# A change to a kernel

A Trainium2 kernel in Tile. Each change is traced through the code before it is run; then its result is given, and at the end why.

## The inputs

The reference program's inputs, by name, type and shape:

~~~text
x: float32 [4, 64, 64, 128]
L0_conv_cv1_w: float32 [64, 64]
L0_conv_cv1_g: float32 [64]
L0_conv_cv1_b: float32 [64]
L0_conv_in_proj_w: float32 [256, 64]
L0_conv_dw_w: float32 [3, 3, 1, 128]
L0_conv_dw_b: float32 [128]
L0_conv_x_proj_w: float32 [4, 36, 128]
L0_conv_dt_w: float32 [4, 128, 4]
L0_conv_dt_b: float32 [4, 128]
L0_conv_A_logs: float32 [512, 16]
L0_conv_Ds: float32 [512]
L0_conv_ln_g: float32 [128]
L0_conv_ln_b: float32 [128]
L0_conv_out_proj_w: float32 [64, 128]
L0_conv_cv2_w: float32 [64, 64]
L0_conv_cv2_g: float32 [64]
L0_conv_cv2_b: float32 [64]
L0_conv_bn0_g: float32 [64]
L0_conv_bn0_b: float32 [64]
L0_conv_c1_w: float32 [3, 3, 64, 64]
L0_conv_c1_b: float32 [64]
L0_conv_bn1_g: float32 [64]
L0_conv_bn1_b: float32 [64]
L0_conv_c2_w: float32 [3, 3, 64, 64]
L0_conv_c2_b: float32 [64]
L0_conv_bn2_g: float32 [64]
L0_conv_bn2_b: float32 [64]
L0_conv_c3_w: float32 [64, 64]
L0_conv_c3_b: float32 [64]
L0_conv_cv_w: float32 [64, 64]
L0_conv_cv_g: float32 [64]
L0_conv_cv_b: float32 [64]
L0_conv_cv3_w: float32 [128, 128]
L0_conv_cv3_g: float32 [128]
L0_conv_cv3_b: float32 [128]
L1_conv_ln1_w: float32 [128]
L1_conv_ln1_b: float32 [128]
L1_conv_in_proj_w: float32 [128, 512]
L1_conv_conv_w: float32 [256, 1, 3, 3]
L1_conv_conv_b: float32 [256]
L1_conv_x_proj_w: float32 [4, 40, 256]
L1_conv_dt_w: float32 [4, 256, 8]
L1_conv_dt_b: float32 [4, 256]
L1_conv_A_log: float32 [1024, 16]
L1_conv_Ds: float32 [1024]
L1_conv_onorm_w: float32 [256]
L1_conv_onorm_b: float32 [256]
L1_conv_out_proj_w: float32 [256, 128]
L1_conv_ln2_w: float32 [128]
L1_conv_ln2_b: float32 [128]
L1_conv_fc1_w: float32 [128, 512]
L1_conv_fc1_b: float32 [512]
L1_conv_fc2_w: float32 [512, 128]
L1_conv_fc2_b: float32 [128]
L2_conv_ln1_w: float32 [128]
L2_conv_ln1_b: float32 [128]
L2_conv_ln2_w: float32 [128]
L2_conv_ln2_b: float32 [128]
L2_conv_rel_pos: float32 [9, 8]
L2_conv_d_w1: float32 [392, 128]
L2_conv_d_b1: float32 [128]
L2_conv_d_w2: float32 [128, 1]
L2_conv_d_b2: float32 [1]
L2_conv_r_w1: float32 [392, 128]
L2_conv_r_b1: float32 [128]
L2_conv_r_w2: float32 [128, 1]
L2_conv_r_b2: float32 [1]
L2_conv_v_w: float32 [128, 128]
L2_conv_v_b: float32 [128]
L2_conv_o_w: float32 [128, 128]
L2_conv_o_b: float32 [128]
L2_conv_eml_gamma: float32 [1]
L2_conv_eml_lam: float32 [1]
L2_conv_eml_bias: float32 [1]
L3_conv_qkv_w: float32 [128, 384]
L3_conv_qkv_b: float32 [384]
L3_conv_proj_w: float32 [128, 128]
L3_conv_proj_b: float32 [128]
L3_conv_rpb: float32 [4, 13, 13]
L3_conv_g1_w: float32 [128, 64]
L3_conv_g1_b: float32 [64]
L3_conv_g2_w: float32 [64, 1]
L3_conv_g2_b: float32 [1]
~~~

## The kernel

This version passes the check below. Parts that the changes do not touch are left out, as marked.

~~~python
from contextlib import ExitStack
import numpy as np
import concourse.bass as bass
import concourse.tile as tile
from concourse import mybir
from concourse.masks import make_identity
F32 = mybir.dt.float32
BF16 = mybir.dt.bfloat16
AF = mybir.ActivationFunctionType
ALU = mybir.AluOpType
AX = mybir.AxisListType
PSUM = bass.MemoryType.PSUM
DRAM = bass.MemoryType.DRAM
P = 128
H = 64
HW = 64
L = HW * HW
T = 512
NCH = L // T
ROWS = T // HW
NS = 16
ND = 4
NG = 16
TS = 1024
HALVES = TS // T
NSTEP = L // TS
# ... lines 27 to 30 left out
def image(t):
    return t.rearrange("p (r w) -> p r w", w=HW)
def chunk(c):
    return slice(c * T, (c + 1) * T)
class Consts:
    def __init__(self, tc, pool, d_gather, d_spread):
        nc = tc.nc
        gather = pool.tile([P, 56], F32, name="gather")
        nc.sync.dma_start(out=gather, in_=d_gather)
        self.gather = [gather[:, 24 - 8 * jj : 56 - 8 * jj] for jj in range(4)]
        self.spread = pool.tile([96, 4, P], BF16, name="spread")
        with tc.tile_pool(name="spread32", bufs=1) as tmp:
            spread = tmp.tile([96, 4, P], F32, name="spread32")
            nc.sync.dma_start(out=spread, in_=d_spread)
            nc.vector.tensor_copy(self.spread, spread)
        self.ident = pool.tile([P, P], F32, name="ident")
        make_identity(nc, self.ident)
        self.ones128 = pool.tile([P, P], F32, name="ones128")
        nc.vector.memset(self.ones128, 1.0 / 128.0)
        self.cen128 = pool.tile([P, P], F32, name="cen128")
        nc.vector.tensor_sub(self.cen128, self.ident, self.ones128)
        self.cen256 = pool.tile([P, P], F32, name="cen256")
        self.neg256 = pool.tile([P, P], F32, name="neg256")
        nc.vector.memset(self.neg256, -1.0 / 256.0)
        nc.vector.tensor_add(self.cen256, self.ident, self.neg256)
        self.eps = pool.tile([P, 1], F32, name="eps")
        nc.vector.memset(self.eps, EPS)
class Counted:
    def __init__(self, engine, plan, kind):
        self.engine, self.plan, self.kind = engine, plan, kind
    def __getattr__(self, name):
        call = getattr(self.engine, name)
        kind = self.kind
        def counted(*args, **kw):
            out = kw.get("out", args[0] if args else None)
            if kind == "PE":
                lhs, rhs = args[1:3]
                us = (4.0e-3 if rhs.dtype == F32 else 1.0e-3) * columns(rhs) * columns(lhs) / P
            elif kind == "ACT":
                us = 1.3 if name == "preload_act_table_set" else 0.2 + 0.85e-3 * columns(out)
                if kw.get("func", args[2] if len(args) > 2 else None) in (AF.Silu, AF.Gelu):
                    us += 1.3
            else:
                us = (1.0e-3 if name.startswith("tensor_scalar") else 2.3e-3) * columns(out)
            self.plan.enter(kind, us)
            return call(*args, **kw)
# ... lines 77 to 83 stand in the diff
FOUR_LANDING = 12.0
ROWS_LANDING = 14.0
class Plan:
    def __init__(self, nc):
        self.nc = nc
# ... lines 89 to 94 stand in the diff
        self.vector, self.sync = nc.vector, nc.sync
    def enter(self, kind, us):
# ... lines 97 to 103 stand in the diff
        else:
            issue()
    def flush(self, *chains):
        posted, self.posted, held = self.posted, [], set()
        for chain, due, issue in posted:
            if chain in chains or due <= self.now and chain not in held:
                issue()
# ... lines 111 to 117 stand in the diff
        at["PE"] = max(at["PE"], self.now) + 1.1
# ... lines 119 to 130 stand in the diff
            kind = "ACT" if what == "TAB" else what
            start = max(plan.at[kind], self.ready)
            if start + USUAL[what] > plan.now + UNIT + SLACK[kind] + more:
                return False
# ... lines 135 to 145 stand in the diff
            self.next, landed = self.next
            self.ready = max(self.ready, landed)
        return True
class ScanWeights:
    def __init__(self, tc, pool, layer, d_xp, d_dtw, d_av):
        nc = tc.nc
        self.layer, self.nct, self.rank = layer, TILES[layer], RANKS[layer]
        nct, rank = self.nct, self.rank
        self.nc, self.pool, self.d_xp, self.d_dtw = nc, pool, d_xp, d_dtw
        n = ND * nct * NG
        av = pool.tile([P, n + 2 * ND * nct], F32, name=f"av{layer}")
        nc.sync.dma_start(out=av, in_=d_av)
        self.a = av[:, 0:n]
        nc.scalar.activation(self.a, self.a, AF.Exp)
        nc.vector.tensor_scalar_mul(self.a, self.a, -1.0)
        self.dtb = av[:, n : n + ND * nct].rearrange("p (k t) -> p k t", k=ND)
        ds = av[:, n + ND * nct :].rearrange("p (t k) -> p t k", t=nct)
        self.dsum = pool.tile([P, nct], F32, name=f"dsum{layer}")
        nc.vector.reduce_sum(self.dsum, ds, axis=AX.X)
    def load(self):
        nct, most = self.nct, max(TILES)
        tile = self.pool.tile([P, most * ND * (H + P)], F32, name="xpdt", tag="xpdt", bufs=1)
        self.xp = tile[:, 0 : nct * ND * H].rearrange("p (t k h) -> p t k h", t=nct, k=ND)
        at = most * ND * H
        self.dtw = tile[:, at : at + ND * nct * P].rearrange("p (k c) -> p k c", k=ND)
        self.nc.sync.dma_start(out=self.xp, in_=self.d_xp)
        for i in range(HALVES):
            self.nc.sync.dma_start(out=self.dtw[i * H : i * H + self.rank], in_=self.d_dtw)
class Task:
    def __init__(self, W, b, ct, first, xcd, yd):
        self.W, self.b, self.ct, self.xcd, self.yd = W, b, ct, xcd, yd
        self.first = first
        self.x_done = False
        self.xc, self.xdd, self.prepared, self.states, self.y = [], {}, {}, {}, None
        self.steps = [
            (k, c) for k in range(ND) for c in (reversed(range(NSTEP)) if k >= 2 else range(NSTEP))
        ]
NU = ND * NSTEP * NG
AHEAD = 22
class Scans:
    def __init__(self, tc, C, pool, psum, dram, tasks, plan):
        self.tc, self.nc, self.C, self.plan = tc, tc.nc, C, plan
        self.pool, self.psum, self.dram, self.tasks = pool, psum, dram, tasks
        self.live, self.later = {}, []
    @staticmethod
    def half(i):
        return slice(i * T, (i + 1) * T)
    @staticmethod
    def view(t, k, c, part, parts):
        n = TS // parts
        at = c * TS + part * n
        if k % 2 == 0:
            return image(t[:, at : at + n])
        return t.rearrange("p (h w) -> p w h", w=HW)[:, at // HW : (at + n) // HW, :]
# ... lines 200 to 206 stand in the diff
            return
        self.plan.flush("side")
        t.xc = [self.pool.tile([P, L], F32, name=f"xc{i}", tag=f"xc{i}", bufs=1) for i in range(t.W.nct)]
        for c in range(NSTEP):
            for i, xc in enumerate(t.xc):
                cols = slice(c * TS, (c + 1) * TS)
                self.nc.sync.dma_start(out=xc[:, cols], in_=t.xcd[i][:, cols])
                yield
    def prepare(self, t, step):
        nc, W, half, post = self.plan, t.W, self.half, self.plan.post
        begin = self.plan.now
        k, c = t.steps[step]
        R = W.rank
        rows = R + 2 * NS
        xd = self.tile("xd", 1, shape=(P, T))
        if t.first is None:
            xdd = t.xdd[step] = self.dram.tile(
                [rows, TS], F32, name="xdd", tag=f"xdd{W.layer}", bufs=(4, 2 * len(t.steps))[W.layer]
            )
            ps = self.bank()
            for ti in range(W.nct):
                for i in range(HALVES):
                    nc.tensor.matmul(
                        image(ps[i * H : (i + 1) * H, :]),
                        W.xp[:, ti, k, :],
                        self.view(t.xc[ti], k, c, i, HALVES),
                        start=ti == 0,
                        stop=ti == W.nct - 1,
                    )
                yield "PE" if ti + 1 < W.nct else "ACT"
            nc.scalar.copy(xd, ps)
            def store_xd():
                for i in range(HALVES):
                    nc.sync.dma_start(out=xdd[:, half(i)], in_=xd[i * H : i * H + rows, :])
            post("prep", store_xd)
            ready = max(self.plan.done, self.plan.now) + LANDING
            yield "PE"
        else:
            xdd, ready = t.first.xdd[step], begin
            for i in range(HALVES):
                nc.sync.dma_start(out=xd[i * H : i * H + R, :], in_=xdd[0:R, half(i)])
# ... lines 248 to 254 stand in the diff
            post("rep", lambda i=i: repeat(i), max(begin + free * UNIT, ready))
        bias = W.dtb[:, k, t.ct : t.ct + 1]
        delta, low = self.tile("delta", 1), self.tile("low", 1)
        for i in range(HALVES):
            ps = self.bank()
            nc.tensor.matmul(
                ps,
                W.dtw[i * H : i * H + R, k, t.ct * P : (t.ct + 1) * P],
                xd[i * H : i * H + R, :],
                start=True,
                stop=True,
            )
            yield "ACT"
            nc.scalar.activation(low[:, half(i)], ps, AF.Abs, bias=bias)
            nc.scalar.activation(delta[:, half(i)], ps, AF.Relu, bias=bias)
            yield "PE" if i + 1 < HALVES else "ACT"
# ... lines 271 to 276 left out
        parts = self.tile("parts", 1, shape=(P, 3, TS), dtype=BF16)
        nc.scalar.copy(parts[:, 0, :], delta)
        nc.gpsimd.tensor_mul(image(low), image(delta), self.view(t.xc[t.ct], k, c, 0, 1))
        yield "POOL"
        t.x_done = step == len(t.steps) - 1
        dud = out["du"] = self.dram.tile([P, TS], F32, name="dud", tag="dud", bufs=3)
        post("prep", lambda: nc.sync.dma_start(out=dud, in_=low))
        nc.gpsimd.tensor_sub(delta, delta, parts[:, 0, :])
        yield "ACT"
        nc.scalar.copy(parts[:, 1, :], delta)
        yield "POOL"
        nc.gpsimd.tensor_sub(parts[:, 2, :], delta, parts[:, 1, :])
        def own(part, j):
            if j == part == 0:
                out["delta"] = self.tile("dp", 2, shape=(96, 4, TS), dtype=BF16)
            nc.sync.dma_start(
                out=out["delta"][32 * part : 32 * part + 32, j, :], in_=parts[32 * j : 32 * j + 32, part, :]
            )
        for i in range(12):
            j, part = divmod(i, 3)
            post("rep", lambda part=part, j=j: own(part, j), begin + (9 + 0.7 * i) * UNIT)
        yield ""
# ... lines 299 to 305 stand in the diff
        t, step, jj, j, g = self.unit(u)
        if g == 0:
            self.plan.flush("prep")
        dud = t.prepared[step]["du"]
        dub = self.live["dub", u] = self.tile("dub", 5)
        src = bass.AP(dud.tensor, dud.offset + 8 * g * TS, [[0, NS], [TS, 8], [1, TS]])
# ... lines 312 to 318 stand in the diff
        dp = t.prepared[step]["delta"]
        da = self.live["da", u] = self.psum.tile([P, TS], F32, name="da", tag="da", bufs=2)
        for i in range(HALVES):
            cols = self.half(i)
            self.nc.tensor.matmul(da[:, cols], self.C.spread[:, jj, :], dp[:, j, cols], start=True, stop=True)
        at = (t.steps[step][0] * t.W.nct + t.ct) * NG + g
        self.nc.scalar.activation(da, da, AF.Exp, scale=t.W.a[:, at : at + 1])
# ... lines 326 to 389 stand in the diff
        first.W.load()
        for _ in self.fetch(first):
            pass
# ... lines 393 to 415 stand in the diff
                    pass
                self.plan.flush("prep", "rep")
            if rest == 0 and 0 < ahead < total // NG:
                n, step = divmod(ahead, NU // NG)
                if step == 0 and self.tasks[n].W is not self.tasks[n - 1].W:
                    self.tasks[n].W.load()
                if step == 0 and fetched < n:
# ... lines 423 to 429 stand in the diff
            next(fetch, None)
            while (pieces.count < rest - 1 or pieces.fits()) and pieces.step():
                pass
            if u >= 0:
                n, i = divmod(u, NU)
                if self.later:
                    self.later.pop(0)()
# ... lines 437 to 443 stand in the diff
class Side:
    def __init__(self, tc, C, pool, psum, dram, x_in, d0, d1, plan):
        self.tc, self.nc, self.C = tc, plan, C
        self.storing, self.free = set(), {}
        self.pool, self.psum, self.dram = pool, psum, dram
        nc = self.nc
        self.fold = self.tile("fold", shape=(P, 32))
        nc.vector.tensor_copy(self.fold, C.ident[:, 0:32])
        for i in range(1, 4):
            nc.vector.tensor_add(self.fold, self.fold, C.ident[:, 32 * i : 32 * i + 32])
        self.x0 = x_in
        nb = x_in.shape[0]
        self.x1 = dram.tile([nb, P, L], F32, name="x1")
        self.x2 = dram.tile([nb, P, L], F32, name="x2")
        self.d0a, self.d0b, d_v0 = d0
        self.v0 = self.tile("v0", tag="v0", shape=(P, d_v0.shape[1]))
        nc.sync.dma_start(out=self.v0, in_=d_v0)
        d_wa, d_wb, d_v1 = d1
        self.v1 = self.tile("v1", tag="v1", shape=(P, d_v1.shape[1]))
# ... lines 463 to 467 left out
        self.cb = self.tile("cb", shape=(P, 2))
# ... lines 469 to 478 left out
        self.bias1 = self.tile("bias1", tag="bias1", shape=(P, 8))
        self.w1a = dram.tile([P, 512], F32, name="w1a")
        self.w1b = dram.tile([P, 1280], F32, name="w1b")
        ps = self.bank()
# ... lines 483 to 488 left out
        ps = self.bank()
# ... lines 490 to 497 left out
        self.xcd, self.yd = {}, {}
        for b in range(nb):
            for layer in range(2):
                for ct in range(TILES[layer]):
                    key = layer, b, ct
                    self.xcd[key] = dram.tile([P, L], F32, name=f"xcd{layer}{b}{ct}")
                    self.yd[key] = dram.tile([P, L], F32, name=f"yd{layer}{b}{ct}")
                    self.xid[key] = dram.tile([P, L], F32, name=f"xid{layer}{b}{ct}")
                    self.szd[key] = dram.tile([P, L], F32, name=f"szd{layer}{b}{ct}")
            self.catd[b] = dram.tile([H, L], F32, name=f"catd{b}")
            self.ld[b] = [dram.tile([H, L], F32, name=f"ld{b}{i}") for i in range(2)]
    def tile(self, name, tag=None, shape=(P, T), bufs=1):
        if (tag or name) in self.storing:
# ... lines 511 to 516 stand in the diff
        if self.nc.running:
            self.free[tag] = max(self.nc.done, self.nc.now) + LANDING
        self.nc.post("side", lambda: self.nc.sync.dma_start(out=out, in_=in_))
    def flush(self):
        self.nc.flush("side")
        self.storing.clear()
    def when(self, hint, tag):
        return hint, self.free.get(tag, 0.0)
    def weights(self, src):
        self.flush()
        wt = self.tile("wts", shape=(P, 1280))[:, 0 : src.shape[1]]
        self.nc.sync.dma_start(out=wt, in_=src)
        return wt
    def act(self, out, in_, func, **kw):
        self.nc.scalar.activation(out, in_, func, **kw)
        if self.nc.running:
            self.nc.scalar.preload_act_table_set("natural_log_exp_and_others")
    def fetch(self, name, src):
        t = self.tile(name, bufs=2)
        self.nc.sync.dma_start(out=t, in_=src)
        self.landed = self.nc.now + LANDING
        return t
    @staticmethod
    def across(d, row, rows, c):
        return bass.AP(d.tensor, d.offset + row * L + c * T, [[T, P // rows], [L, rows], [1, T]])
    def tap(self, ps, lhs, pad, row, dx, **kw):
        out, at = slice(max(1 - dx, 0), min(HW + 1 - dx, HW)), slice(max(dx - 1, 0), min(HW - 1 + dx, HW))
        self.nc.tensor.matmul(image(ps)[:, :, out], lhs, pad[:, row : row + ROWS, at], **kw)
    def rows(self, pad, part, src, first, count):
        nc = self.nc
        a, b = max(first, 0), min(first + count, HW)
        if a > first:
            nc.gpsimd.memset(pad[part, 0 : a - first, :], 0.0)
        if b < first + count:
            nc.gpsimd.memset(pad[part, b - first : count, :], 0.0)
        nc.sync.dma_start(out=pad[part, a - first : b - first, :], in_=image(src)[:, a:b, :])
    def halves(self, load):
        tiles = []
        def start(n):
            pad = self.tile("pad", shape=(P, HW // 2 + 2, HW), bufs=2)
            load(pad, n)
            tiles.append((pad, self.nc.now + ROWS_LANDING))
        start(0)
        return tiles, start
    def depthwise(self, w, bias, src, dst):
# ... lines 562 to 565 left out
        nc.gpsimd.tensor_mul(
            diag,
            self.fold[0 : 3 * n].unsqueeze(1).to_broadcast([3 * n, 12, n]),
            w[0 : 3 * n].unsqueeze(2).to_broadcast([3 * n, 12, n]),
        )
        def load(pad, m):
            i, half = divmod(m, 2)
            for dy in range(3):
                self.rows(pad, slice(dy * n, (dy + 1) * n), src[i * n : (i + 1) * n], half * HW // 2 + dy - 1, HW // 2)
        tiles, start = self.halves(load)
        for m in range(8):
            i, half = divmod(m, 2)
            pad, landed = tiles.pop()
            yield "PE", landed
            ps = self.bank()
            for dx in (1, 0, 2):
                for j in range(4):
                    self.tap(
                        ps[j * n : (j + 1) * n, :], diag[:, 3 * i + dx, :], pad[0 : 3 * n], j * ROWS,
# ... lines 585 to 588 left out
                yield "PE" if dx != 2 else self.when("TAB", "o")
            o = self.tile("o")
            self.act(o, ps, AF.Silu, bias=bias[:, i : i + 1])
            self.store("o", self.across(dst, i * n, n, 4 * half), o)
    def conv(self, w, src):
        lo, hi = slice(0, H), slice(H, P)
        yield "SP"
        self.flush()
        def load(pad, half):
            self.rows(pad, hi, src, half * HW // 2 - 1, HW // 2 + 2)
            self.rows(pad, lo, src, half * HW // 2, HW // 2)
        tiles, start = self.halves(load)
        for c in range(0, NCH, 2):
            if c % 4 == 0:
                pad, landed = tiles.pop()
# ... lines 604 to 606 left out
            ps = self.bank()
            for t, (dy, dx) in enumerate(((0, 1), (0, 0), (0, 2), (2, 0), (2, 1), (2, 2))):
                part = hi if dy else slice(0, P)
                for j, half in enumerate((lo, hi)):
                    row = (c % 4 + j) * ROWS + dy
                    self.tap(ps[half, :], w[part, dx + 3 * (dy > 0), :], pad[part], row, dx, start=t == 0, stop=t == 5)
                yield "PE" if t < 5 else "ACT"
            yield c, ps
    def centered(self, xs, i):
        C, ps = self.C, self.bank()
        if len(xs) == 1:
            self.nc.tensor.matmul(ps, C.cen128, xs[0], start=True, stop=True)
        else:
            for n, x in enumerate(xs):
                self.nc.tensor.matmul(ps, C.cen256 if n == i else C.neg256, x, start=n == 0, stop=n == 1)
        return ps
    def norm(self, xs, out, then):
        nc, C = self.nc, self.C
        ds, sqs = [], []
        for i in range(len(xs)):
# ... lines 627 to 629 left out
            nc.scalar.copy(d, ps)
            ds.append(d)
            if len(xs) == 1:
                sq = self.tile("sq")
                nc.scalar.activation(sq, ps, AF.Square)
                sqs.append(sq)
# ... lines 636 to 641 left out
        ps = self.bank()
# ... lines 643 to 648 left out
        nc.scalar.activation(rs, ps, AF.Ln, bias=C.eps, scale=1.0 / len(xs))
# ... lines 650 to 786 left out
        for ct in range(2):
            yield from self.depthwise(self.dww1[:, ct, :], self.dwb1[:, ct, :], self.xid[1, b, ct], self.xcd[1, b, ct])
    def post1(self, b, chunks=range(NCH), wt=None):
# ... lines 790 to 793 left out
        def start(c):
            big = self.tile("big", shape=(P, 4, T))
            for ct in range(2):
                nc.sync.dma_start(out=big[:, ct, :], in_=self.yd[1, b, ct][:, chunk(c)])
            for ct in range(2):
                nc.sync.dma_start(out=big[:, 2 + ct, :], in_=self.szd[1, b, ct][:, chunk(c)])
# ... lines 800 to 803 left out
        for c in chunks:
            ns = []
            yield from self.norm(ys, ns, "ACT")
            x = self.fetch("x", self.x1[b, :, chunk(c)])
            for ct, n in enumerate(ns):
                nc.scalar.activation(n, n, AF.Identity, scale=self.onw[:, ct : ct + 1], bias=self.onb[:, ct : ct + 1])
                yield "POOL"
                nc.gpsimd.tensor_mul(n, n, szs[ct])
                yield "ACT" if ct == 0 else "PE"
            ps = self.bank()
            for ct, n in enumerate(ns):
                nc.tensor.matmul(ps, outp[:, ct, :], n, start=ct == 0, stop=ct == 1)
            yield "ACT"
            x2 = self.tile("x2")
            nc.scalar.copy(x2, ps)
# ... lines 819 to 825 left out
            for m in range(4):
                ps = self.bank()
# ... lines 828 to 830 left out
                yield "PE" if m < 3 else "TAB"
            self.act(hid, hid, AF.Gelu)
            yield "PE"
            ps = self.bank()
# ... lines 835 to 845 left out
class Aside(Side):
    def __init__(self, side, n, spans, bank):
        self.__dict__.update(side.__dict__)
        self.storing, self.free = set(), {}
        parts = [span[:, i * T : (i + 1) * T] for span in spans for i in range(NCH)]
        big, parts = n * NCH // 2, parts[NCH:]
        self.big = spans[0][:, big * T : (big + 4) * T].rearrange("p (i t) -> p i t", i=4)
        self.parts, self.turn, self.own_bank = dict(), 0, bank
        names = ("d0", "d1", "sq", "x2", "o", "x", "x'")
        for i, name in enumerate(names):
            self.parts[name] = parts[n * len(names) + i]
    def tile(self, name, tag=None, shape=(P, T), bufs=1):
        tag = tag or name
        if tag == "big":
            return self.big
        if bufs == 2:
            self.turn += 1
            tag += "'" * (self.turn % 2)
        return self.parts[tag]
    def bank(self):
# ... lines 866 to 868 left out
def order(nb):
    scans = [(layer, b) for layer in range(2) for b in range(nb)]
    side = [("pre0", b, None, (0, b)) for b in range(1, nb)]
    for b in range(nb):
        side += [("convs", b, None, None), ("post0", b, (0, b), None), ("pre1", b, (0, b), (1, b))]
    side += [("post1", b, (1, b), None) for b in range(nb - 1)]
    at = {which: n for n, which in enumerate(scans)}
    side = [(name, b, at.get(after, -1), at.get(before, len(scans))) for name, b, after, before in side]
    return scans, side
def scan_layers(tc, C, nb, x_in, d0, s0, d1, s1, out):
    nc = tc.nc
    with ExitStack() as es:
        pool = es.enter_context(tc.tile_pool(name="scan", bufs=1))
        side_pool = es.enter_context(tc.tile_pool(name="side", bufs=1))
        psum = es.enter_context(tc.tile_pool(name="psum", bufs=1, space=PSUM))
        dram = es.enter_context(tc.tile_pool(name="dram", bufs=1, space=DRAM))
        Ws = [ScanWeights(tc, pool, i, *d) for i, d in enumerate((s0, s1))]
        plan = Plan(nc)
        side = Side(tc, C, side_pool, psum, dram, x_in, d0, d1, plan)
        side.x2 = out
        groups, work = order(nb)
        tasks, group = [], []
        for n, (layer, b) in enumerate(groups):
            first = None
            for ct in range(TILES[layer]):
                xcd = [side.xcd[layer, b, i] for i in range(TILES[layer])]
                t = Task(Ws[layer], b, ct, first, xcd, side.yd[layer, b, ct])
                first = first or t
                tasks.append(t)
                group.append(n)
        scans = Scans(tc, C, pool, psum, dram, tasks, plan)
        last = {g: group.index(g) * NU - AHEAD - NG - 1 for g in range(1, len(groups))}
        last[len(groups)] = NU * len(tasks) - 16
        lane, current, credit = None, None, 0.0
        def between(n, i):
            nonlocal lane, current, credit
            u = n * NU + i
            done = group[n] - (1 if i >= 8 or n and group[n - 1] == group[n] else 2)
            left, rate = -(lane.count if lane else 0), 0.0
            for name, b, after, before in ([current] if lane else []) + work:
                left += PIECES[name]
                rate = max(rate, left / max(last[before] - 8 - u, 1))
            credit = min(max(credit, 0.0) + max(rate, PACE), 50.0)
            while lane or work:
                if not lane:
# ... lines 914 to 920 stand in the diff
                if not lane.step():
                    lane = None
                credit -= 1.0
        with tc.manual_schedule():
            for _ in side.pre0(0):
                pass
            nc.scalar.preload_act_table_set("natural_log_exp_and_others")
            scans.run(between)
            plan.flush("side")
            plan.running = False
            spans = [pool.tile([P, L], F32, name=name, tag=name, bufs=1) for name in ("xc0", "xc1", "y")]
# ... lines 932 to 938 stand in the diff
                lanes = [lane for lane in lanes if next(lane, None) is not None]
NB = 9
PW = HW + 2
HR = HW // 2 + 2
class Edges:
    def __init__(self, tc, C, es, nb, x_in, x_out, d_w, d_rel, d_v):
        self.nc, self.C, self.x_in, self.x_out = tc.nc, C, x_in, x_out
        nc = self.nc
        wp = es.enter_context(tc.tile_pool(name="l2w", bufs=1))
        self.pool = es.enter_context(tc.tile_pool(name="l2k", bufs=1))
        self.psum = es.enter_context(tc.tile_pool(name="l2p", bufs=1, space=PSUM))
        self.dram = es.enter_context(tc.tile_pool(name="l2d", bufs=1, space=DRAM))
        w = wp.tile([P, d_w.shape[1]], F32, name="w")
        nc.sync.dma_start(out=w, in_=d_w)
# ... lines 953 to 956 left out
        v = wp.tile([P, d_v.shape[1]], F32, name="v")
# ... lines 958 to 969 left out
        for m in range(2):
            ps = self.bank()
            nc.tensor.matmul(ps[:, 0:NB], rel[:, m * P : (m + 1) * P], rel[:, 2 * P :], start=True, stop=True)
            nc.vector.tensor_scalar_add(self.relb[:, m, :], ps[:, 0:NB], b1[:, m : m + 1])
            ps = self.bank()
            nc.tensor.matmul(ps[:, 0:1], self.wcen[:, m, :], ln1b, start=True, stop=True)
            nc.vector.tensor_scalar_add(self.relb[:, m, :], self.relb[:, m, :], ps[:, 0:1])
            ps = self.bank()
# ... lines 978 to 981 left out
        ps = self.bank()
# ... lines 983 to 992 left out
        ps = self.bank()
# ... lines 994 to 997 left out
        nc.vector.tensor_copy(fold, C.ident[:, 0:32])
        for j in range(1, 4):
            nc.vector.tensor_add(fold, fold, C.ident[:, 32 * j : 32 * j + 32])
# ... lines 1001 to 1004 left out
        for j in range(4):
            part = slice(32 * j, 32 * j + 32)
            nc.vector.tensor_copy(self.mass[part, part], row[part].to_broadcast([32, 32]))
# ... lines 1008 to 1017 left out
        for tiles in self.near:
            for t in tiles:
                nc.gpsimd.memset(t, 0.0)
        for t in self.vals:
            nc.vector.tensor_copy(t.rearrange("p h w -> p (h w)"), vb.to_broadcast([P, HR * PW]))
        self.norm = [wp.tile([P, NCH, T], F32, name=f"norm{i}") for i in range(min(nb, 2))]
        self.rstd = wp.tile([P, NCH, T], F32, name="rstd")
    def bank(self):
        return self.psum.tile([P, T], F32, name="mm", tag="mm", bufs=2)
    def tile(self, name, bufs=1, shape=(P, T)):
        return self.pool.tile(list(shape), F32, name=name, tag=name, bufs=bufs)
    def statistics(self, b, c):
        nc, C, at = self.nc, self.C, {}
        d = self.norm[b % 2][:, c, :]
        def load():
            at["x"] = self.tile("xs", 2)
            nc.sync.dma_start(out=at["x"], in_=self.x_in[b, :, chunk(c)])
        def center():
            ps = self.bank()
            nc.tensor.matmul(ps, C.cen128, at["x"], start=True, stop=True)
            nc.scalar.copy(d, ps)
        def square():
            at["sq"] = self.tile("sqs")
            nc.gpsimd.tensor_mul(at["sq"], d, d)
        def variance():
            self.variance(at["sq"], self.rstd[:, c, :])
        return [load, center, square, variance]
    def variance(self, sq, out):
        ps = self.bank()
        self.nc.tensor.matmul(ps, self.C.ones128, sq, start=True, stop=True)
        self.nc.scalar.copy(out, ps)
    def project(self, b, c):
        nc = self.nc
        n = self.norm[b % 2][:, c, :]
        s, r = divmod(c, 4)
        def scale():
            nc.gpsimd.tensor_mul(n, n, self.rstd[:, c, :])
        def part(i):
            ps = self.bank()
            nc.tensor.matmul(ps, self.wnei[:, i, :], n, start=True, stop=True)
            self.rows(self.near[i][s], 1 + r * ROWS, image(ps), i)
            if c == 4:
                self.rows(self.near[i][0], HR - 1, image(ps)[:, 0:1, :], i)
        return [scale] + [lambda i=i: part(i) for i in range(2)]
    def rows(self, pad, first, some, i):
        to = pad[:, first : first + some.shape[1], 1 : 1 + HW]
        self.nc.scalar.activation(to, some, AF.Identity, bias=self.inb[:, i : i + 1])
    def values(self, b, s):
        def part(c, rows, first):
            ps = self.bank()
            n = self.norm[b % 2][:, c, rows.start * HW : rows.stop * HW]
            ps = ps[:, 0 : n.shape[1]]
            self.nc.tensor.matmul(ps, self.vw, n, start=True, stop=True)
            self.rows(self.vals[s], first, image(ps), 2)
        pieces = [lambda r=r: part(4 * s + r, slice(0, ROWS), 1 + r * ROWS) for r in range(4)]
# ... lines 1073 to 1075 left out
        for first, second in self.near:
            self.nc.scalar.copy(second[:, 0, :], first[:, HR - 2, :])
    def edges(self, b, s, side):
        nc = self.nc
        out, steps, gone = {}, 2 * NB, 0
        def add_up(m, t, hids):
            if t == 0:
                out[m] = self.psum.tile([P, T], F32, name="out", tag=f"out{m}", bufs=1)
            for j in range(4):
                nc.tensor.matmul(
                    out[m][32 * j : 32 * j + 32, :],
                    self.w2[:, m, t, :],
                    hids[j // 2][:, j % 2, :],
                    start=t == 0,
                    stop=t == NB - 1,
                )
# ... lines 1092 to 1172 left out
    def gather(self, b, s, half, alone=False):
# ... lines 1174 to 1177 left out
        def load(t):
            gd = half["gd"]
            spread[t] = self.tile("spread", 2, (P, 4, T))
            src = bass.AP(gd.tensor, gd.offset + t * T, [[0, P], [32 * T, 4], [1, T]])
            nc.sync.dma_start(out=spread[t], in_=src)
        def gate(t, pair):
# ... lines 1184 to 1188 left out
            part = acc if t == 0 else self.tile("part", 2, (P, 2, T))
# ... lines 1190 to 1198 left out
    def outputs(self, b, s, half):
        nc, C = self.nc, self.C
        half["var"] = None
        def output(j):
            at = {}
            def load():
                at["x"] = self.tile("xo", 2)
# ... lines 1206 to 1211 left out
            def square():
                at["sq"] = self.tile("sqo")
# ... lines 1214 to 1229 left out
def staggered(chunks):
    pieces = [chunk[0] for chunk in chunks[:1]]
# ... lines 1232 to 1235 left out
def first_ahead(chunks):
    pieces = [chunk[0] for chunk in chunks[:1]]
# ... lines 1238 to 1243 left out
def layer2(tc, C, nb, x_in, x_out, d_w, d_rel, d_v):
    with ExitStack() as es:
# ... lines 1246 to 1253 left out
        with tc.manual_schedule():
# ... lines 1255 to 1258 left out
            for b in range(nb):
                for s in range(2):
# ... lines 1261 to 1269 left out
                    if halves:
                        first = [halves[-3][2]["var"]] if len(halves) > 2 else []
# ... lines 1272 to 1304 left out
def layer3(tc, C, nb, x_in, y_out, d_w, d_v, d_b, d_rpb, d_mask):
    nc = tc.nc
    NH, HD = 4, 32
    with ExitStack() as es:
        dram = es.enter_context(tc.tile_pool(name="l3d", bufs=1, space=DRAM))
        wp = es.enter_context(tc.tile_pool(name="l3w", bufs=1))
        one = es.enter_context(tc.tile_pool(name="l3a", bufs=1))
        work = es.enter_context(tc.tile_pool(name="l3k", bufs=2))
        psum = es.enter_context(tc.tile_pool(name="l3p", bufs=2, space=PSUM))
# ... lines 1314 to 1327 left out
        line = wp.tile([NH * ND2, P], F32, name="line")
# ... lines 1329 to 1334 left out
        for i, t in enumerate(CASES):
            mask = work.tile([P, NKR * HW], F32, name="mask", tag="mask")
            nc.sync.dma_start(out=mask, in_=d_mask[:, i, :])
            for h in range(NH):
                for r in range(2):
                    dist = first_key_row(t) - (2 * t + r) + KS
                    src = bass.AP(
# ... lines 1342 to 1355 left out
        for b in range(nb):
# ... lines 1357 to 1360 left out
            for c in range(NCH):
                cols = slice(c * T, (c + 1) * T)
# ... lines 1363 to 1389 left out
            for t in range(NQ):
# ... lines 1391 to 1402 left out
                total = work.tile([P, NH], F32, name="total", tag="total")
# ... lines 1404 to 1432 left out
                ps = psum.tile([P, 3, P], F32, name="ps", tag="ps", bufs=1)
# ... lines 1434 to 1446 left out
def cols(*arrays):
# ... lines 1448 to 1466 left out
def selectors():
    gather = np.zeros((P, 4, 32), np.float32)
    for p in range(P):
        for jj in range(4):
            gather[p, jj, 8 * jj + p % 8] = 1.0
    spread = np.tile(np.transpose(gather, (2, 1, 0)), (3, 1, 1))
    gather = np.concatenate([gather[:, 3, :], np.zeros((P, 24), np.float32)], 1)
# ... lines 1474 to 1545 left out
def layers(tc, nb, x_in, y_out, units, d0, s0, d1, s1, d2, d3):
    with ExitStack() as es:
        const = es.enter_context(tc.tile_pool(name="const", bufs=1))
        dram = es.enter_context(tc.tile_pool(name="between", bufs=1, space=DRAM))
        C = Consts(tc, const, *units)
# ... lines 1551 to 1566 left out
        return nc.dram_tensor(name, a.shape, mybir.dt.from_np(a.dtype), kind="ExternalInput").ap()
# ... lines 1568 to 1587 left out
~~~

## The check

Each version is built for the chip and then run in the instruction-level simulator with its race detector on. The run must end, and the outputs must be finite and agree with the reference within bounds. A version can fail by a data race, a semaphore race, a deadlock, NaN or inf, wrong values, a read of memory that it has not written, or a refusal by the build. The simulator fills memory that was never written with NaN and refuses most reads of bytes that still belong to an earlier tile. Tile gives a tile its slot at its first write; tiles of one tag take their slots in the order in which the code first writes them, while other ready work may be reordered; a deadlock over slots is found when the kernel is built.

## Change 1, to the kernel above

~~~diff
--- before.py
+++ after.py
@@ -77,7 +77,7 @@
         return counted
 def columns(t):
     return int(np.prod(t.shape[1:]))
-UNIT = 3.85
+UNIT = 3.6
 USUAL = dict(PE=2.1, ACT=0.7, TAB=3.3, POOL=1.3)
 SLACK = dict(PE=1.2, ACT=2.2, POOL=3.0)
 LANDING = 8.0
@@ -89,6 +89,7 @@
         self.at = dict(PE=0.0, ACT=0.0, POOL=0.0)
         self.now, self.done = 0.0, 0.0
         self.posted, self.running = [], False
+        self.lanes, self.holder = {}, None
         self.tensor = Counted(nc.tensor, self, "PE")
         self.scalar = Counted(nc.scalar, self, "ACT")
         self.gpsimd = Counted(nc.gpsimd, self, "POOL")
@@ -97,7 +98,7 @@
         self.done = self.at[kind] = max(self.at[kind], self.done) + us
     def start(self):
         self.at = dict(PE=0.0, ACT=0.0, POOL=0.0)
-        self.done, self.running = 0.0, True
+        self.done, self.running, self.holder = 0.0, True, None
     def post(self, chain, issue, due=0.0):
         if self.running:
             self.posted.append((chain, max(self.done, due), issue))
@@ -111,7 +112,7 @@
             else:
                 held.add(chain)
                 self.posted.append((chain, due, issue))
-    def slot(self, u, sums):
+    def slot(self, u, sums, copies):
         at = self.at
         self.now = u * UNIT
         self.flush()
@@ -119,12 +120,19 @@
         at["ACT"] = max(at["ACT"], at["PE"]) + 1.1
         at["POOL"] = max(at["POOL"], self.now - 1.2) + 2.4
         at["PE"] += sums
+        at["ACT"] += copies
 class Lane:
-    def __init__(self, plan, gen):
-        self.plan, self.gen = plan, gen
+    def __init__(self, plan, name, gen):
+        self.plan, self.name, self.gen = plan, name, gen
+        plan.lanes[name] = self
         self.next, self.ready, self.count = "", 0.0, 0
+    def blocked(self):
+        first = self.count == 0 or self.next.startswith("PE")
+        return first and self.plan.holder not in (None, self.name)
     def fits(self, more=0.0):
         plan = self.plan
+        if self.blocked():
+            return False
         for what in self.next.split():
             if what == "SP":
                 return self.ready <= plan.now
@@ -135,11 +143,17 @@
         return True
     def step(self):
         plan = self.plan
+        while self.blocked():
+            plan.lanes[plan.holder].step()
         plan.done = max(self.ready, plan.now)
+        reads = "ACT" in self.next or "TAB" in self.next
         try:
             self.next = next(self.gen)
         except StopIteration:
             return False
+        finally:
+            if reads and plan.holder == self.name:
+                plan.holder = None
         self.ready = plan.done
         self.count += 1
         if isinstance(self.next, tuple):
@@ -200,7 +214,8 @@
     def tile(self, name, bufs, tag=None, shape=(P, TS), dtype=F32):
         return self.pool.tile(list(shape), dtype, name=name, tag=tag or name, bufs=bufs)
     def bank(self):
-        return self.psum.tile([P, T], F32, name="mp", tag="mp", bufs=1)
+        self.plan.holder = "prep"
+        return self.psum.tile([P, T], F32, name="ms", tag="ms", bufs=1)
     def fetch(self, t):
         if t.first:
             t.xc = t.first.xc
@@ -248,7 +263,7 @@
             yield "PE", self.plan.now + LANDING
         out = t.prepared[step] = {}
         def repeat(i):
-            rep = out["BC"[i]] = self.tile("rep" + "BC"[i], 2)
+            rep = out["BC"[i]] = self.tile("rep" + "BC"[i], 2 - i)
             src = bass.AP(xdd.tensor, xdd.offset + (R + i * NS) * TS, [[TS, NS], [0, 8], [1, TS]])
             nc.sync.dma_start(out=rep, in_=src)
         for i, free in enumerate((5, 8)):
@@ -299,7 +314,8 @@
     def unit(self, u):
         n, i = divmod(u, NU)
         step, g = divmod(i, NG)
-        jj, j = divmod(g, 4)
+        i, jj, j = g // 8, g % 8 // 2, g % 2
+        j += 2 * i
         t = self.tasks[n]
         return t, step, jj, j, 4 * j + jj
     def load(self, u):
@@ -312,7 +328,9 @@
         self.nc.sync.dma_start(out=dub, in_=src)
     def times_b(self, u):
         t, step, jj, j, g = self.unit(u)
-        dbu = self.live["dbu", u] = self.tile("dbu", 3)
+        if u % 2 == 0:
+            self.live["h", u // 2] = self.tile("h", 3, shape=(P, 2, TS))
+        dbu = self.live["h", u // 2][:, u % 2, :]
         self.nc.gpsimd.tensor_mul(dbu, self.live.pop(("dub", u)), t.prepared[step]["B"])
     def decay(self, u):
         t, step, jj, j, g = self.unit(u)
@@ -326,64 +344,94 @@
     def scan(self, u):
         nc = self.nc
         t, step, jj, j, g = self.unit(u)
-        back = t.steps[step][0] >= 2
-        way = slice(None, None, -1) if back else slice(None)
-        if g == 0:
-            t.states[step] = self.tile("state", 2, shape=(P, NG))
-        da, dbu = self.live.pop(("da", u)), self.live.pop(("dbu", u))
+        way = slice(None, None, -1) if t.steps[step][0] >= 2 else slice(None)
+        da, pair = self.live.pop(("da", u)), self.live["h", u // 2]
+        h = pair[:, u % 2, :]
         nc.vector.tensor_tensor_scan(
+            h[:, way],
             da[:, way],
-            da[:, way],
-            dbu[:, way],
-            0.0 if step % NSTEP == 0 else t.states[step - 1][:, g : g + 1],
+            h[:, way],
+            0.0 if step % NSTEP == 0 else t.states[step - 1][:, u % NG : u % NG + 1],
             ALU.mult,
             ALU.add,
         )
+        if u % 2:
+            hc = self.live["hc", u // 2] = self.tile("hc", 2, shape=(P, 2, TS))
+            nc.vector.tensor_mul(hc, pair, t.prepared[step]["C"].unsqueeze(1).to_broadcast([P, 2, TS]))
+    def save(self, p):
+        t, step, jj, j, g = self.unit(2 * p)
+        pair = self.live.pop(("h", p))
+        i = 2 * p % NG
+        if i == 0:
+            t.states[step] = self.tile("state", 2, shape=(P, NG))
         if step % NSTEP < NSTEP - 1:
-            end = 0 if back else TS - 1
-            nc.vector.tensor_copy(t.states[step][:, g : g + 1], da[:, end : end + 1])
-        hc = self.live["hc", u] = self.tile("hc", 6)
-        nc.vector.tensor_mul(hc, da, t.prepared[step]["C"])
-    def sum_so_far(self, u, i):
+            end = 0 if t.steps[step][0] >= 2 else TS - 1
+            self.nc.scalar.copy(t.states[step][:, i : i + 2], pair[:, :, end])
+    def bring_c(self, u):
+        t, step, jj, j, g = self.unit(u)
+        c = self.psum.tile([P, TS], F32, name="C", tag="C", bufs=1)
+        self.nc.scalar.copy(c, t.prepared[step]["C"])
+        t.prepared[step]["C"] = c
+    @staticmethod
+    def part(t, k, c, b):
+        y = t[:, b * L // 2 : (b + 1) * L // 2]
+        if k % 2 == 0:
+            return y[:, c * T : (c + 1) * T]
+        n = TS // HW
+        return y.rearrange("p (r w) -> p w r", w=HW)[:, c * n : (c + 1) * n, :]
+    @staticmethod
+    def like_part(ps, k):
+        return ps if k % 2 == 0 else ps.rearrange("p (w r) -> p w r", r=HW // 2)
+    def sum_so_far(self, u):
         t, step, jj, j, g = self.unit(u)
         k, c = t.steps[step]
-        if i == 0:
-            self.live["yps"] = self.psum.tile([P, TS], F32, name="yps", tag="yps", bufs=1)
+        b = u % NG // 8
+        yps = self.live["yps"] = self.psum.tile([P, T], F32, name="yps", tag="yps", bufs=1)
         if k == 0:
-            if step == 0 and i == 0:
+            if step == 0 and b == 0:
                 t.skip = self.tile("skip", 1, shape=(P, P))
                 self.nc.vector.tensor_scalar_mul(t.skip, self.C.ident, t.W.dsum[:, t.ct : t.ct + 1])
-            lhs, rhs = t.skip, t.xc[t.ct]
+            for i in range(HALVES):
+                self.nc.tensor.matmul(
+                    image(yps[i * H : (i + 1) * H, :]),
+                    t.skip[:, b * H : (b + 1) * H],
+                    self.view(t.xc[t.ct], k, c, i, HALVES),
+                    start=True,
+                    stop=False,
+                )
         else:
-            lhs, rhs = self.C.ident, t.y
-        out = image(self.live["yps"][:, self.half(i)])
-        self.nc.tensor.matmul(out, lhs, self.view(rhs, k, c, i, HALVES), start=True, stop=False)
-    def add_up(self, u, i):
-        for v in range(u - 3, u + 1):
-            t, step, jj, j, g = self.unit(v)
-            cols = self.half(i)
             self.nc.tensor.matmul(
-                self.live["yps"][32 * j : 32 * j + 32, cols],
-                self.C.gather[jj],
-                self.live["hc", v][:, cols],
-                start=False,
-                stop=jj == 3,
+                self.like_part(yps, k), self.C.ident, self.part(t.y, k, c, b), start=True, stop=False
             )
-            if i == HALVES - 1:
-                del self.live["hc", v]
+    def add_up(self, p):
+        hc = self.live.pop(("hc", p))
+        for v in range(2):
+            t, step, jj, j, g = self.unit(2 * p + v)
+            for i in range(HALVES):
+                at = i * H + 32 * v
+                out = self.live["yps"][at : at + 32, :]
+                if t.steps[step][0] % 2 == 0:
+                    rhs = hc[:, v, self.half(i)]
+                else:
+                    rhs = hc[:, v, :].rearrange("p (r i l) -> p r i l", i=HALVES, l=ROWS)[:, :, i, :]
+                    out = out.rearrange("p (r l) -> p r l", l=ROWS)
+                self.nc.tensor.matmul(out, self.C.gather[jj], rhs, start=False, stop=jj == 3)
     def keep(self, u):
         nc = self.nc
         t, step, jj, j, g = self.unit(u)
-        if g != NG - 1:
+        k, c = t.steps[step]
+        b = u % NG // 8
+        if step == 0 and b == 0:
+            t.y = self.pool.tile([P, L], F32, name="y", tag="y", bufs=1)
+        nc.scalar.copy(self.part(t.y, k, c, b), self.like_part(self.live.pop("yps"), k))
+        if step < len(t.steps) - 1:
             return
-        k, c = t.steps[step]
-        if step == 0:
-            t.y = self.pool.tile([P, L], F32, name="y", tag="y", bufs=1)
-        nc.scalar.copy(self.view(t.y, k, c, 0, 1), image(self.live.pop("yps")))
-        if step == len(t.steps) - 1:
-            for c in range(NSTEP):
-                cols = slice(c * TS, (c + 1) * TS)
-                self.later.append(lambda t=t, cols=cols: nc.sync.dma_start(out=t.yd[:, cols], in_=t.y[:, cols]))
+        for i in range(HALVES):
+            for v in range(2):
+                at, to = i * H + 32 * v, b * H + 32 * v
+                src = t.y[at : at + 32, b * L // 2 : (b + 1) * L // 2].rearrange("p (a x) -> p a x", x=T)
+                dst = t.yd[to : to + 32, :].rearrange("p (a i x) -> p a i x", i=HALVES, x=T)[:, :, i, :]
+                self.later.append(lambda src=src, dst=dst: nc.sync.dma_start(out=dst, in_=src))
     def run(self, between):
         total = NU * len(self.tasks)
         first = self.tasks[0]
@@ -393,23 +441,27 @@
         for _ in self.prepare(first, 0):
             pass
         self.plan.start()
-        pieces, fetch, fetched = Lane(self.plan, iter(())), iter(()), 0
+        pieces, fetch, fetched = Lane(self.plan, "prep", iter(())), iter(()), 0
         for u in range(-7, total):
             if u >= 0:
                 self.scan(u)
-            if u >= 2:
-                self.keep(u - 2)
             if 0 <= u + 3 < total:
                 self.times_b(u + 3)
+            if u > 0 and u % 2 == 0:
+                self.add_up(u // 2 - 1)
+                self.save(u // 2 - 1)
+            if u > 0 and u % 8 == 0:
+                self.keep(u - 1)
+            if u >= 0 and u % NG == 0:
+                self.bring_c(u)
             if 0 <= u + 2 < total:
                 self.decay(u + 2)
-            if u >= 0 and u % NG in (2, 3):
-                self.sum_so_far(u, u % NG - 2)
-            if u >= 0 and u % 4 == 3:
-                self.add_up(u, 0)
-            if u > 0 and u % 4 == 0:
-                self.add_up(u - 1, 1)
-            self.plan.slot(u, (1.6 if u % 4 in (0, 3) else 0.0) + (2.1 if u % NG in (2, 3) else 0.0))
+            if u >= 0 and u % 8 == 0:
+                self.sum_so_far(u)
+            even, eighth, first_one = u % 2 == 0, u % 8 == 0, u % NG == 0
+            self.plan.slot(
+                u, 1.6 * even + 1.0 * eighth, 0.25 * even + 0.7 * eighth + 1.1 * first_one
+            )
             ahead, rest = divmod(u + AHEAD, NG)
             if rest == 0:
                 while pieces.step():
@@ -423,7 +475,7 @@
                     fetch, fetched = self.fetch(self.tasks[n]), n
                     for _ in range(self.tasks[n].W.nct):
                         next(fetch, None)
-                pieces = Lane(self.plan, self.prepare(self.tasks[n], step))
+                pieces = Lane(self.plan, "prep", self.prepare(self.tasks[n], step))
             n, step = divmod(ahead + 1, NU // NG)
             if step == 0 and fetched < n < len(self.tasks) and self.tasks[n - 1].x_done:
                 fetch, fetched = self.fetch(self.tasks[n]), n
@@ -437,7 +489,8 @@
                 between(n, i)
             if 0 <= u + 7 < total:
                 self.load(u + 7)
-        self.add_up(total - 1, 1)
+        self.add_up(total // 2 - 1)
+        self.save(total // 2 - 1)
         self.keep(total - 1)
         while self.later:
             self.later.pop(0)()
@@ -511,6 +564,7 @@
             self.flush()
         return self.pool.tile(list(shape), F32, name=name, tag=tag or name, bufs=bufs)
     def bank(self):
+        self.nc.holder = "side"
         return self.psum.tile([P, T], F32, name="ms", tag="ms", bufs=1)
     def store(self, tag, out, in_):
         self.storing.add(tag)
@@ -914,7 +968,7 @@
                     if work[0][2] > done:
                         break
                     current = work.pop(0)
-                    lane = Lane(plan, getattr(side, current[0])(current[1]))
+                    lane = Lane(plan, "side", getattr(side, current[0])(current[1]))
                 late = last[current[3]] <= u or any(last[w[3]] <= u for w in work)
                 if not late and (credit < 1.0 or not lane.fits(0.06 * credit)):
                     break
@@ -932,7 +986,10 @@
             wt = side.weights(side.w1b)
             lanes = [side] + [
                 Aside(side, n, spans, bank)
-                for n, bank in enumerate((scans.bank, lambda: psum.tile([P, TS], F32, name="da", tag="da", bufs=2)[:, 0:T]))
+                for n, bank in enumerate(
+                    lambda name=name, bufs=bufs: psum.tile([P, TS], F32, name=name, tag=name, bufs=bufs)[:, 0:T]
+                    for name, bufs in (("C", 1), ("da", 2))
+                )
             ]
             lanes = [lane.post1(nb - 1, range(n, NCH, 3), wt) for n, lane in enumerate(lanes)]
             while lanes:
~~~

### Trace

1. Hunks in order.
 - `UNIT` goes 3.85 to 3.6. `Plan` gains `lanes` and `holder`, `slot` gains `copies`.
 - `Lane` gains a name, `blocked()`, and clearing of `holder`.
 - `Scans.bank` moves from PSUM tag "mp" to "ms", which `Side` also uses.
 - "repC" goes to one buffer.
 - `unit` reorders groups.
 - "dbu" becomes pairs "h" (3 × [P,2,TS]). The scan writes `h` and "hc" becomes 2 pairs.
 - New are `save`, `bring_c` (PSUM "C"), `part`, `like_part`; `sum_so_far`, `add_up`, `keep` use a one-bank "yps" and a folded `t.y`.
 - `run` is reordered. The tail's Aside banks use "C" and "da".

2. PSUM space. "da" is 2 × 4 KiB (4 banks), "C" 4 KiB (2), "yps" 2 KiB (1), "ms" 1. The total is 8 of 8 banks. In SBUF the old dbu 12 + hc 24 + rep 16 = 52 KiB; the new h 24 + hc 16 + rep 12 = 52 KiB. Space is unchanged.

3. Group order. For index 0: i=0, jj=0, j=0, group 0. Index 1: j=1, group 4. Index 7: jj=3, j=1, group 7. Index 8: j=2, jj=0, group 8. Index 15: j=3, jj=3, group 15. All 16 groups appear once, and `g == 0` still falls on index 0. A pair shares jj and has j = 2b+v, so channels 32j+8jj.. land in rows 32v of block b. State columns use `u % NG` both in `save` (`i : i + 2`) and in `scan`, so they agree.

4. Does "h" with 3 slots close a cycle? Pair q is first written at u=2q-3 by `times_b`. The last reader of pair q-3 is `save(q-3)`, issued at u=2(q-3)+2=2q-4, one trip earlier. Live pairs are q-2, q-1 and q, which is three. Pair 0 is allocated at u=-3, pair 1 at -1, pair 2 at 1, and pair 3 at u=3 after `save(0)` at u=2. It closes.

5. "hc" pair p is written at u=2p+1 and read by `add_up(p)` at 2p+2, so two slots suffice. "da" for u+2 is written after `scan(u)` was issued, so its two slots also suffice. The last pair is handled after the loop by `add_up(total // 2 - 1)` and `save`.

6. Scan operands. The output is `h[:, way]`, in0 is `da` in PSUM, in1 is the same `h[:, way]`. Only one tensor input is in PSUM, which meets the Trainium skill's PSUM page (two PSUM inputs would read the second as zeros). Output and in1 coincide element for element in the same direction, so each value is read before its place is replaced. `tensor_mul(hc, pair, C...)` has SBUF and PSUM inputs, also one of each.

7. State. At step 0, `save(0)` at u=2 writes columns 0:2. The last columns 14:16 come at u=16, after `scan(16)`, which reads only column 0; column 14 is read at u=30. For step%4==3 nothing is written, and the next step starts from 0.0, so the unwritten tile is never read. A tile of step s is first written at 16s+2, after the last reader of step s-2's tile at 16s-1.

8. "repC" with one buffer: can its next DMA be issued before `bring_c` reads the old one? Preparing step s+1 begins at u=16s-6. `repeat(1)` is due at begin+8·UNIT, that is u=16s+2 or later. `bring_c` for step s is issued at 16s. For s=0: begins at -6, due at 2, reader at 0. The forced flush of "rep" comes at 16(s+1)-6=16s+10, still after the reader and before the next `bring_c` at 16s+16. The flush of "prep" in `load` leaves "rep" alone. It closes.

9. PSUM "C": `bring_c` at 16s is issued after the last multiplication of step s-1 at u=16s-1. The next multiplication is `scan(16s+1)`, after the copy, and reads the replaced dictionary entry. GpSimd does not touch it.

10. "yps". `sum_so_far` runs at u%8==0, after `keep(u-1)` has issued the read of the old tile. `add_up` for pairs of that block runs at u+2, +4, +6 and +8, the last just before `keep`. For k=0 two start matmuls cover partitions 0-63 and 64-127; by the PSUM page the clearing is per bank and quadrant, so neither clears the other's bits. Later 32-row matmuls accumulate with jj 0 to 3.

11. Layout for even k. Half i, column x of chunk c holds position 1024c+512i+x and is kept at column c·512+x. The store's `(a i x)` view gives the same position, in shapes [32,4,512] on both sides. `skip[:, b*H:(b+1)*H]` selects channels 64b.. for both halves.

12. Layout for odd k. Scan index is w·64+h with h=16hh+8i+l. The `(r i l)` split has r=4w+hh, and the output index r·8+l is w·32+8hh+l. `like_part` reads it as [P,16,32] with row 8hh+l, and `part` stores that row at the 16 columns of chunk c. In even order, row 8a+l stands for h=16a+8i+l: the same map. It closes.

13. `t.y` reuse. The last step's block 0 adds four stores at index 8 and block 1 adds four at the next task's u=0, popped at indices 0 to 3. The next task's `y` is first written at index 8. `between` admits readers of `yd` across a group only from i>=8. The order holds.

14. The shared "ms" slot: can one lane allocate while the other's reader is not issued? `bank()` sets `holder`; a lane at count 0 or at "PE" is blocked by the other's hold, and `step` drives the holder until its "ACT" or "TAB" step clears it. In `prepare`, "PE", then "ACT", then "PE" bracket each bank, and both Abs and Relu run in one step. `depthwise` reads in its "TAB" step. `start()` resets the hold left by the prologue. The holder is never itself blocked, so the loop advances. Parts of `norm`, `conv`'s users and `post1` are left out, so their yields cannot be checked.

15. Tail: the lambdas bind `name` and `bufs` as defaults; "C" and "da" keep their shapes and tags. "C"'s last reader has been issued by then.

16. Forecast: no fault appears in the printed lines. The riskiest new access is the shared "ms" bank, closed by `while self.blocked(): plan.lanes[plan.holder].step()`, with a remaining risk of a build deadlock in yields not printed. The version is expected to pass.

Verdict before the run: it passes the check (chance of passing: 77 in 100).

### Result

The version passed the check. It also gave the right result on a Trainium2 chip.

## Why change 1 passed

A near version deadlocked:

~~~text
DeadlockException: Deadlock detected!
Tile ms_2442 (needed by I-2443, InstMatmult from kernel.py::76) is waiting for a slot of tag 'ms' (without tag= or offset=, a tile's tag is its name) of pool 'psum' (bufs=1); all of that tag's slots are held by ms_2412.
Tile h_2474 (needed by I-2475, InstTensorTensor from kernel.py::333) is waiting for a slot of tag 'h' (without tag= or offset=, a tile's tag is its name) of pool 'scan' (bufs=3); all of that tag's slots are held by h_2368, h_2404, h_2450.
[cut]
~~~

From that version to this one:

~~~diff
--- before.py
+++ after.py
@@ -128,5 +128,6 @@
         self.next, self.ready, self.count = "", 0.0, 0
     def blocked(self):
-        return self.next.startswith("PE") and self.plan.holder not in (None, self.name)
+        first = self.count == 0 or self.next.startswith("PE")
+        return first and self.plan.holder not in (None, self.name)
     def fits(self, more=0.0):
         plan = self.plan
~~~

The easiest place to break is PSUM tag "ms". `Scans.bank` now takes it too, with `bufs=1`, so `prepare` and the side work share one slot. A second tile needs the first one's readers issued, or Tile can find a slot deadlock. `bank()` records the holder, and `while self.blocked(): plan.lanes[plan.holder].step()` drives it until a step hinted "ACT" or "TAB" clears the hold.

A fresh lane has `next` equal to "", so a test on "PE" alone misses its first step. For a task with `t.first is None`, that step of `prepare` already runs `ps = self.bank()` and a matmul before any yield. `first = self.count == 0 or self.next.startswith("PE")` covers it.

The near version lacks the `self.count == 0` term. Its message shows `ms_2442`, needed by matmul I-2443, waiting while `ms_2412` holds the slot. Likely that matmul is the first one of a fresh `prepare`; the message does not name the lane. The wait on "h" is likely a consequence, since the reader of the held tile stands later in the code's order. The rule on slots comes from the message and the stated Tile behaviour.

The pairs in "h" fit: pair q is first written at trip 2q-3, after `save(q-3)` at 2q-4.

The trace in hindsight. One clause of step 14 is false: no "PE" hint comes before the first bank that `prepare` takes when `t.first is None`, so "PE" does not bracket each bank. Step 14 decided it: it picked the shared "ms" bank, described how `step` drives the holder (step 16 quotes the loop), and named the count 0 case, which is exactly what the near version lacks. It did not point out that the first step of `prepare` takes a bank before any yield. Step 14 also rested on left-out lines: the yields inside `norm`, the users of `conv` and `post1`. The build settles that doubt for slots. The recounts agree: 8 of 8 PSUM banks, 52 KiB before and after in step 2, and "repC" due at 2 after its reader at 0 in step 8. The passing run and the correct result on the chip bear out the layouts of steps 11 and 12.

To carry over. When two interleaved generators come to share a one-buffer PSUM tag, check that the guard also covers each generator's first step, which has no hint yet and may already take the bank.
